# A change to a kernel

A Trainium2 kernel in raw Bass. Each change is traced through the code before it is run; then its result is given, and at the end why.

## The inputs

From the reference program:

~~~python
kernel_name = 'mk_adaln_d1_jaxref_r8_f4a0f6'
~~~

The reference program's inputs, by name, type and shape:

~~~text
L0_attn_x: float32 [2, 1024, 256]
L0_attn_Wq: float32 [256, 2048]
L0_attn_bq: float32 [2048]
L0_attn_Wk: float32 [256, 2048]
L0_attn_bk: float32 [2048]
L0_attn_Wv: float32 [256, 2048]
L0_attn_bv: float32 [2048]
L0_attn_Wo: float32 [2048, 256]
L0_attn_bo: float32 [256]
L0_ffn_wq_gate: int32 [704, 256]
L0_ffn_s_gate: float32 [704]
L0_ffn_wq_up: int32 [704, 256]
L0_ffn_s_up: float32 [704]
L0_ffn_wq_down: int32 [256, 704]
L0_ffn_s_down: float32 [256]
L0_c: float32 [2, 256]
L0_wmod: float32 [256, 1536]
~~~

## The kernel

This version passes the check below. Parts that the changes do not touch are left out, as marked.

~~~python
from contextlib import ExitStack
import numpy as np
import concourse.bass as bass
from concourse import mybir
F32 = mybir.dt.float32
F32R = mybir.dt.float32r
BF16 = mybir.dt.bfloat16
I32 = mybir.dt.int32
ALU = mybir.AluOpType
ACT = mybir.ActivationFunctionType
AX = mybir.AxisListType.X
P = 128
# ... lines 13 to 17 left out
KT = DIM // P
NQ = SEQ // P
NTT = TOK // P
CH = 512
NCH = TOK // CH
HM = (HID + P - 1) // P
HLAST = HID - (HM - 1) * P
FULL = HM - 1
PAIRS = HEADS // 2
UNITS = 2 * BATCH
TILES = UNITS * NQ
SQUARE = 32
EPS = 1e-5
SCALE = DH ** -0.5
WHOLE = 256.0
ZERO_POINT = 128.0
MASKED = -3.0e38
COL_BQ, COL_BK, COL_BV = 0, HEADS, 2 * HEADS
COL_C = 3 * HEADS
COL_SG = COL_C + BATCH * KT
COL_SU = COL_SG + HM
COL_SD = COL_SU + HM
NCOLS = COL_SD + KT
SROWS = NCOLS - COL_SG
MOD_SA, MOD_CA, MOD_SB, MOD_CB, MOD_GA, MOD_GB = (KT * j for j in range(6))
LATE_PAIRS = [(which, p) for p in range(HM // 2) for which in range(2)]
DOWN_PAIRS = HM // 2
GU = 8
GU_F32 = 4
NORMAL_AT = {6: 2}
EARLY_NORMAL_AT = {9: 3}
TURN_AT = {7: (4,), 8: (5,), 13: (6,), 14: (7,)}
LOW_AT = {0: (2,), 1: (3,), 8: (4, 5), 14: (6,), 15: (7,)}
PAUSE_AT = {1: 1}
OUT_TILES = [(2 * n, 2) for n in range(NTT // 2 - 2)] + [(n, 1) for n in range(NTT - 4, NTT)]
ORDER = [0, 7, 1, 6, 2, 5, 3, 4]
P_AT = [0, 1, 9, 11, 0, 3, 9, 13]
P_BLOCKS = 18
ALL_UNITS = PAIRS * UNITS
SIDE = (7, 6, 5)
SIDE_STEPS = [s for s in range(NQ) if ORDER[s] in SIDE]
N_SIDE = len(SIDE)
SIDE_DMAS = P // SQUARE
def has_side(u, step):
    return step in SIDE_STEPS and u != ALL_UNITS - 1
T_GROUPS = [0 if s in SIDE_STEPS else (t + 4) // 4 for s, t in enumerate(ORDER)]
T_UNIT = sum(T_GROUPS)
def first_group(u, step):
    here = T_GROUPS if u != ALL_UNITS - 1 else [(t + 4) // 4 for t in ORDER]
# ... lines 67 to 112 stand in the diff
    TENSOR_PLAN: """turn:6.0- turn:7.0- turn:7.1- make:P0- make:P1- xn2:0 xn2:1 make:W00- make:W01- make:W10- make:W11-
        xn2:2 xn2:3 ffn:0 ffn:1 ffn:2 ffn:3 ffn:4 ffn:5""",
    SCALAR_PLAN: """exp:7- turn:6.0- turn:7.0- turn:7.1- silu_table:0 high:P0- normal:0 normal:1 normal:2 normal:3
        normal:4 normal:5 normal:6 normal:7 high:P1- h2out:0 h2out:1 h2out:2 silu:0 h2out:3 silu:1 gu:0 silu:2 gu:1 silu:3 gu:2
# ... lines 117 to 125 stand in the diff
    plan = last.get(u, {}).get(plan, plan)
    for token in plan.split():
        what, name = token.rstrip("+-").split(":")
        v = u + {"+": 1, "-": -1}.get(token[-1], 0)
        if what == "split":
            which = "QKVO".index(name)
            n = v // UNITS + (which != WO)
            if v % UNITS == (0 if which == WO else 2) and n < PAIRS and v < ALL_UNITS:
                out.append((what, which, n))
        elif name[0] in "LDXB":
            kind = {"L": "late", "D": "down", "X": "width", "B": "bias"}[name[0]]
            out.append((what, v, (kind, int(name[1:] or 0))))
        elif what in ("float", "largest", "moments", "newton", "normal", "ffn", "silu", "gu", "xn", "xout", "xlow",
                      "gates", "bias", "gated", "xn2", "h2out", "silu_table", "mods"):
            out.append((what, v, (int(name),)))
        elif name[0] in "KQ":
            if 1 <= v < ALL_UNITS:
                out.append((what, v, ("qk", v, int(name[0] == "K"), int(name[1]))))
# ... lines 144 to 151 stand in the diff
                out.append((what, v, piece))
        elif v == -1 and name[0] == "P":
            out.append((what, v, ("v", 0, 2 + int(name[1]))))
        elif 0 <= v < ALL_UNITS:
            if name[0] == "P":
                out.append((what, v, ("pv", v, int(name[1]))))
            elif name[0] == "W":
                out.append((what, v, ("wo", v, int(name[1]), int(name[2]))))
            else:
                out.append((what, v, tuple(int(x) for x in name.split("."))))
    return out
FIRST_QK = [("qk", 0, 1, 0), ("qk", 0, 0, 0), ("qk", 0, 1, 1), ("qk", 0, 0, 1)]
FIRST_V = [("v", 0, 0), ("v", 0, 1)]
BEFORE_LOOP = FIRST_QK + FIRST_V + [piece for what, _, piece in unit_plan(TENSOR_PLAN, 0) if what == "make"]
PIECES = FIRST_QK + FIRST_V + [piece for u in range(ALL_UNITS + 1) for what, _, piece in unit_plan(TENSOR_PLAN, u)
                               if what == "make"]
PIECE_AT = {piece: n for n, piece in enumerate(PIECES)}
RANK = {piece: sum(other[0] == piece[0] for other in PIECES[:n]) for piece, n in PIECE_AT.items()}
PER_PASS = {"qk": 4 * UNITS, "v": 2 * UNITS, "pv": 2 * UNITS, "wo": 4 * UNITS, "gate": 0, "bias": 0, "late": 0, "down": 0, "width": 0}
PIECES_PER_PASS = sum(PER_PASS.values())
class Span:
    def __init__(self, first, last, i=None):
        self.i = i
        self.units = range(first, last) if i is None else range(first + UNITS, last + UNITS)
    def work(self, plan):
        return [x for u in self.units for x in unit_plan(plan, u)]
    def count(self, n, per_round):
        return n if self.i is None else self.i * per_round + (n - per_round)
    def pieces(self, piece):
        return self.count(PIECE_AT[piece] + 1, PIECES_PER_PASS)
    def rank(self, piece, more=0):
        return self.count(RANK[piece] + more, PER_PASS[piece[0]])
    def bank(self, piece):
        return PIECE_AT[piece] % 2
    def before(self, piece):
        n = PIECE_AT[piece]
        return PIECES[n - 2] if n >= 2 else None
    def tiles(self, u, step):
        return self.count(u * NQ + step, TILES)
    def passes(self, n):
        return self.count(n, 1)
    def groups(self, u, step, more=0):
        return self.count(u * T_UNIT + first_group(u, step) + more, UNITS * T_UNIT)
    def swaps(self, piece, earlier=0):
        return self.count((RANK[piece] - 4 - earlier) // 2 * 32 + 32, PER_PASS["qk"] // 2 * 32)
    def cosines(self, piece):
        return self.count(RANK[piece] - 3, PER_PASS["qk"])
    def sides(self, u, step, more=0):
        return self.count(u * N_SIDE + sum(s < step for s in SIDE_STEPS) + more, UNITS * N_SIDE)
    def units_done(self, u, each=1):
        return self.count((u + 1) * each, UNITS * each)
def unit_batch(u):
    return u // 2 % BATCH
def build(nc, x, wq, bq, wk, bk, wv, bv, wo, bo, wq_gate, s_gate, wq_up, s_up, wq_down, s_down, c, wmod,
          cos, sin, out):
    with ExitStack() as ctx:
        def sem(name):
            return ctx.enter_context(nc.semaphore(name))
        base = (nc.sbuf_base + 31) // 32 * 32
        KB = 1024
        A_HTH, A_HTL, A_Y = 0, 16 * KB, 32 * KB
        A_QK, A_V, A_PT = 48 * KB, 80 * KB, 112 * KB
        A_W, A_ROPE, A_RAW, A_P, A_SMALL = 148 * KB, 172 * KB, 188 * KB, 194 * KB, 194 * KB + 512 * P_BLOCKS
        A_WO, A_O = A_W + 12 * KB, A_W + 16 * KB
        A_SIDE = nc.sbuf_usable_end // 32 * 32 - base - 14 * KB - 512
        small_at = [A_SMALL]
        def at(name, offset, shape, dt):
            return nc.alloc_sbuf_tensor_at(name, shape, dt, offset=base + offset)
        def small(name, shape, dt):
            size = int(np.prod(shape[1:])) * (2 if dt == BF16 else 4)
            t = at(name, small_at[0], shape, dt)
            small_at[0] += (size + 31) // 32 * 32
            return t
        hT_hi = at("hT_hi", A_HTH, [P, KT, TOK], F32R)
        hT_lo = at("hT_lo", A_HTL, [P, KT, TOK], F32R)
        y = at("y", A_Y, [P, NTT, DIM], F32)
        qk_hi = at("qk_hi", A_QK, [P, 2, 2, SEQ], F32R)
        qk_lo = at("qk_lo", A_QK + 16 * KB, [P, 2, 2, SEQ], F32R)
        qk_cos = at("qk_cos", A_QK + 16 * KB, [P, 2, 2, SEQ], F32)
        v_hi = at("v_hi", A_V, [P, BATCH, NQ, 2 * DH], F32R)
        v_lo = at("v_lo", A_V + 16 * KB, [P, BATCH, NQ, 2 * DH], F32R)
        pT_hi = at("pT_hi", A_PT, [P, NQ + 1, CH], F32R)
        pT_lo = at("pT_lo", A_PT + 18 * KB, [P, NQ + 1, CH], F32R)
        w_hi = at("w_hi", A_W, [P, 3, KT, 2 * DH], F32R)
        w_lo = at("w_lo", A_W + 6 * KB, [P, 3, KT, 2 * DH], F32R)
        wo_hi = at("wo_hi", A_WO, [P, 2, DIM], F32R)
        wo_lo = at("wo_lo", A_WO + 2 * KB, [P, 2, DIM], F32R)
        o_hi = at("o_hi", A_O, [P, 2, CH], F32R)
        o_lo = at("o_lo", A_O + 4 * KB, [P, 2, CH], F32R)
        cos_sb = at("cos_sb", A_ROPE, [P, SEQ], F32)
        sin_sb = at("sin_sb", A_ROPE + 4 * KB, [P, SEQ], F32)
        straight = at("straight", A_ROPE + 8 * KB, [P, 2, CH], F32)
        swapped = at("swapped", A_ROPE + 12 * KB, [P, 2, CH], F32)
        w_raw = at("w_raw", A_RAW, [P, 3, KT, 2 * DH], F32)
        wo_raw = at("wo_raw", A_RAW + 4 * KB, [P, 2, DIM], F32)
# ... lines 247 to 253 stand in the diff
        cols = small("cols", [P, NCOLS], F32)
        bq_s = small("bq_s", [P, HEADS], F32)
        tanh_c = small("tanh_c", [P, BATCH * KT], F32)
        silu_c = small("silu_c", [P, BATCH * KT], F32)
        mod = small("mod", [P, 6 * KT, BATCH], F32)
        sign = small("sign", [P, 2 * KT, BATCH], F32)
        magnitude = small("magnitude", [P, 2 * KT, BATCH], F32)
        bn = small("bn", [P, NTT, 6], F32)
        mv = small("mv", [P, NTT, 2], F32)
        var = small("var", [P, NTT], F32)
        root = small("root", [P, NTT], F32)
        rstd = small("rstd", [P, NTT], F32)
        newton = small("newton", [P, NTT], F32)
        neg_max = small("neg_max", [P, NQ], F32)
        row_sum = small("row_sum", [P, 2, NQ], F32)
        inv_sum = small("inv_sum", [P, 2, NQ], F32)
        assert small_at[0] <= A_SIDE, (small_at[0], A_SIDE)
        x_in = at("x_in", A_QK, [P, NTT, DIM], F32)
        wmod_a = at("wmod_a", A_QK + 24 * KB, [P, KT, 4, DIM], F32)
        xn = at("xn", A_PT, [P, NTT, DIM], F32)
        h32 = at("h32", A_PT + 28 * KB, [P, 4, CH], F32)
        wmod_g = at("wmod_g", A_V + 8 * KB, [P, KT, 2, DIM], F32)
        wo_all = at("wo_all", A_Y, [P, HEADS, DIM], F32)
        straight_b = at("straight_b", A_V + 24 * KB, [P, 2, CH], F32)
        swapped_b = at("swapped_b", A_V + 28 * KB, [P, 2, CH], F32)
        b_rows = at("b_rows", A_P, [3 * HEADS, P], F32)
        c_rows = at("c_rows", A_P + 512, [BATCH * KT, P], F32)
        s_rows = at("s_rows", A_O + 1024, [SROWS, P], F32)
        bo_wide = at("bo_wide", A_O, [P, DIM], F32)
        x2 = at("x2", A_QK, [P, NTT, DIM], F32)
        int_main = [at("int_gate", A_HTH, [P, 4, DIM], I32), at("int_up", A_HTH + 8 * KB, [P, 4, DIM], I32)]
        f_main = [at("f_gate", A_HTH, [P, 4, DIM], F32), at("f_up", A_HTH + 8 * KB, [P, 4, DIM], F32)]
        int_rest = at("int_rest", A_HTL, [P, 2, HM - 4, DIM], I32)
        f_rest = at("f_rest", A_HTL, [P, 2, HM - 4, DIM], F32)
        int_down = at("int_down", A_RAW, [P, KT, HM * P], I32)
        f_down = at("f_down", A_RAW, [P, KT, HM * P], F32)
        wg_hi = at("wg_hi", A_ROPE, [P, KT, 2 * HID], F32R)
        wg_full = [at("gate_full", A_V, [P, KT, HM * P], F32), at("up_full", A_V + 16 * KB, [P, KT, FULL * P], F32)]
        wd_hi = at("wd_hi", A_W, [P, HM, DIM], F32R)
        def late_parts(which, first, size):
# ... lines 294 to 300 left out
        wd_full = at("wd_full", A_QK + 16 * KB, [P, HM, DIM], F32)
        h2_32 = [at("h2_32a", A_HTH + 4 * KB, [P, 2, CH], F32), at("h2_32b", A_HTH + 12 * KB, [P, 2, CH], F32),
                 at("h2_32c", A_V + 8 * KB, [P, 2, CH], F32), at("h2_32d", A_V + 12 * KB, [P, 2, CH], F32)]
        g_row = [at("ga_row", A_V + 22 * KB, [P, BATCH, DIM], F32), at("gb_row", A_QK + 22 * KB, [P, BATCH, DIM], F32)]
        xn2 = [at("xn2_0", A_HTL + 4 * KB, [P, 4, DIM], F32), at("xn2_1", A_HTL + 12 * KB, [P, 4, DIM], F32),
               at("xn2_2", A_V + 24 * KB, [P, 4, DIM], F32), at("xn2_3", A_V + 28 * KB, [P, 4, DIM], F32)]
        gu = [at("gu_a", A_ROPE + 11 * KB, [P, 2, CH], F32), at("gu_b", A_PT + 32 * KB, [P, 2, CH], F32)]
        gu_hi = at("gu_hi", A_PT, [P, GU, CH], F32R)
        gu_lo = at("gu_lo", A_PT + 2 * KB * GU, [P, GU, CH], F32R)
        gated = at("gated", A_ROPE + 11 * KB, [P, DIM], F32)
        silu_g = at("silu_g", A_P + 4 * KB, [P, 2, CH], F32)
        guess = small("guess", [P, NTT], I32)
        shift_x2 = small("shift_x2", [P, NTT], F32)
        largest = small("largest", [P, 7], F32)
        largest_rest, largest_last = largest[:, 2:4], largest[:, 4:6]
# ... lines 316 to 318 left out
        assert small_at[0] <= A_SIDE, (small_at[0], A_SIDE)
# ... lines 320 to 362 left out
        side_written = {t: sem(f"side_written{t}") for t in SIDE}
        side_landed = {t: sem(f"side_landed{t}") for t in SIDE}
        side_hi_ready = {t: sem(f"side_hi_ready{t}") for t in SIDE}
        side_ready = {t: sem(f"side_ready{t}") for t in SIDE}
# ... lines 367 to 458 left out
        def _(sp):
            def load_w(j, n):
# ... lines 461 to 464 left out
                sp.dma_start(w_buffers[j][0], src).then_inc(raw_ready[j], 16)
            def load_x(n):
                sp.dma_start(x_in[:, 4 * n:4 * n + 4, :], x_t[:, 4 * n:4 * n + 4, :]).then_inc(x_ready[n], 16)
            def load_mod(j, part, done):
                sp.dma_start(wmod_a[:, :, j, :], wmod_t[:, :, part, :]).then_inc(done, 16)
            sp.dma_start(c_rows[:, :], c.rearrange("b (k p) -> (b k) p", p=P)).then_inc(c_ready, 16)
            load_x(0)
            load_x(1)
            load_mod(0, 0, wmod_a_ready)
            load_mod(1, 1, wmod_a_ready)
            for n, src in enumerate((bq, bk, bv)):
                sp.dma_start(b_rows[n * HEADS:n * HEADS + HEADS, :], src.rearrange("(h d) -> h d", d=DH))\
                    .then_inc(b_rows_ready, 16)
            load_w(WK, 0)
            load_w(WQ, 0)
            load_x(2)
            load_x(3)
            sp.dma_start(cos_sb[:, :], cos).then_inc(tables_ready, 16)
            sp.dma_start(sin_sb[:, :], sin).then_inc(tables_ready, 16)
            load_w(WV, 0)
            load_mod(2, 3, wmod_b_ready)
            load_mod(3, 4, wmod_b_ready)
            for j, part in enumerate((2, 5)):
                sp.dma_start(wmod_g[:, :, j, :], wmod_t[:, :, part, :]).then_inc(wmod_b_ready, 16)
            sp.wait_ge(zeroed, 1)
            for src, r0 in ((s_gate, 0), (s_up, HM)):
                sp.dma_start(s_rows[r0:r0 + HM - 1, :], src[0:(HM - 1) * P].rearrange("(m p) -> m p", p=P))\
                    .then_inc(s_rows_ready, 16)
                sp.dma_start(s_rows[r0 + HM - 1:r0 + HM, 0:HLAST],
                             src[(HM - 1) * P:HID].rearrange("(a p) -> a p", a=1)).then_inc(s_rows_ready, 16)
            sp.dma_start(s_rows[2 * HM:SROWS, :], s_down.rearrange("(k p) -> k p", p=P)).then_inc(s_rows_ready, 16)
            def swap_halves(ps, piece):
                q = RANK[piece] % 2
                src, dst = rope_buffers(piece)
                sp.wait_ge(straight_ready, ps.rank(piece, 1))
                if RANK[piece] >= 6:
                    sp.nop(nofuse=True)
                    sp.wait_ge(qk_ready, ps.rank(piece, -1))
                half = DH // 2
                for a, b in ((0, half), (half, 0)):
                    sp.dma_start(dst[a:a + half, q, :], src[b:b + half, q, :])\
                        .then_inc(first_swapped[RANK[piece]] if piece in FIRST_QK else swapped_ready[q], 16)
            def move_squares(ps, u, step):
                t = ORDER[step]
                sp.wait_ge(squares_ready, ps.sides(u, step, 1))
# ... lines 510 to 515 stand in the diff
                for j in range(P // SQUARE):
                    sp.dma_start(dst[j * SQUARE:j * SQUARE + SQUARE, :, :], src[j]).then_inc(side_landed[t], 16)
            def run(ps):
                for u in ps.units:
                    n = u // UNITS + 1
                    for what, _, piece in unit_plan(SYNC_PLAN, u):
                        if what == "swap":
                            swap_halves(ps, piece)
                        elif what == "side":
                            move_squares(ps, u, *piece)
                        else:
                            move_back(ps, u, *piece)
                    if n < PAIRS and u % UNITS == 1:
                        for j, shared in ((WK, WK), (WQ, WQ), (WV, WO)):
                            sp.wait_ge(w_ready[shared], ps.passes(n))
                            load_w(j, ps.passes(n))
                    if n < PAIRS and u % UNITS == 2:
                        sp.wait_ge(w_ready[WV], ps.passes(n + 1))
                        load_w(WO, ps.passes(n))
            for piece in FIRST_QK:
                swap_halves(Span(0, 0), piece)
            sp.dma_start(bo_wide[:, :], bo.rearrange("(a n) -> a n", a=1).broadcast_to([P, DIM]))\
                .then_inc(wo_all_ready, 16)
            sp.dma_start(wo_all[:, :, :], wo_t).then_inc(wo_all_ready, 16)
            sp.wait_ge(w_ready[WV], 1)
            load_w(WO, 0)
            run(Span(0, 1))
            with sp.Fori(0, LAST) as i:
                run(Span(1, 1 + UNITS, i))
            sp.wait_ge(piece_made, PIECE_AT[("qk", ALL_UNITS - 3, 0, 1)] + 1)
            for n, src in enumerate((wq_gate, wq_up)):
                sp.dma_start(int_main[n][:, :, :], src[0:4 * P, :].rearrange("(m p) d -> p m d", p=P))\
                    .then_inc(ints_ready[n], 16)
                sp.dma_start(int_rest[:, n, 0, :], src[4 * P:5 * P, :]).then_inc(ints_ready[2], 16)
                sp.dma_start(int_rest[0:HLAST, n, 1, :], src[5 * P:HID, :]).then_inc(ints_ready[2], 16)
            run(Span(ALL_UNITS - 3, ALL_UNITS - 2))
            for j in range(4):
                sp.wait_ge(w_ready[j], PAIRS)
            down_src = wq_down.rearrange("(k p) h -> p k h", p=P)
            sp.dma_start(int_down[:, :, 0:HID], down_src).then_inc(ints_ready[3], 16)
            sp.dma_start(int_down[:, :, HID:HM * P], down_src[:, :, FULL * P:HID]).then_inc(ints_ready[3], 16)
# ... lines 557 to 562 stand in the diff
            sp.wait_ge(scores_ready, ALL_UNITS * NQ)
            load_x2(2)
            load_x2(3)
            for first, size in OUT_TILES:
                sp.wait_ge(out_ready, first + size)
                sp.dma_start(out_t[:, first:first + size, :], y[:, first:first + size, :]).then_inc(stored, 16)
            sp.wait_ge(stored, 16 * len(OUT_TILES))
        @block.gpsimd
        def _(pool):
            pool.memset(s_rows[:, :], 0.0).then_inc(zeroed, 1)
            pool.memset(largest[:, :], 0.0).then_inc(largest_cleared, 1)
            pool.memset(ident[:, :], 0.0).then_inc(pool_chain, 1)
            pool.memset(mask_wide[:, :], 0.0).then_inc(pool_chain, 1)
            pool.wait_ge(pool_chain, 2)
            pool.affine_select(out=ident[:, :], in_=ident[:, :], compare_op=ALU.not_equal, fill=1.0, base=0,
                               pattern=[[-1, P]], channel_multiplier=1).then_inc(consts_ready, 1)
            pool.affine_select(out=mask_wide[:, SEQ - P:SEQ], in_=mask_wide[:, SEQ - P:SEQ], compare_op=ALU.is_ge,
                               fill=MASKED, base=0, pattern=[[-1, P]], channel_multiplier=1).then_inc(mask_ready, 1)
            def w_low(j, n):
                raw, hi, lo = w_buffers[j]
                pool.wait_ge(w_hi_ready[j], n + 1)
                pool.tensor_tensor(lo, raw, hi.bitcast(F32), ALU.subtract).then_inc(w_ready[j], 1)
            def rotate(ps, piece):
                _, unit, which, chunk = piece
                q = RANK[piece] % 2
                pool.wait_ge(swapped_ready[q], ps.swaps(piece))
                at_ = slice(chunk * CH, chunk * CH + CH)
                pool.tensor_tensor(swapped[:, q, :], swapped[:, q, :], sin_sb[:, at_], ALU.mult).then_inc(rotated, 1)
                pool.wait_ge(cos_ready, ps.cosines(piece))
                pool.wait_ge(rotated, ps.rank(piece, 1))
                pool.tensor_tensor(swapped[:, q, :], swapped[:, q, :], qk_cos[:, unit % 2, which, at_], ALU.add).then_inc(qk_sum, 1)
            def qk_low(ps, piece):
                _, unit, which, chunk = piece
                pool.wait_ge(qk_hi_ready, ps.rank(piece, 1))
                hi, lo = qk_at(unit % 2, which, chunk * CH, CH)
                pool.tensor_tensor(lo, swapped[:, RANK[piece] % 2, :], hi.bitcast(F32), ALU.subtract).then_inc(qk_ready, 1)
            def side_low(ps, u, step):
                t = ORDER[step]
                if u == 0:
                    pool.wait_ge(hT_ready, GROUPS4)
                pool.wait_ge(side_hi_ready[t], ps.units_done(u))
                pool.tensor_tensor(turned_at(t, 0, t + 1)(pT_lo).rearrange("p k (i c) -> p k i c", c=SQUARE), from_squares(side_p[t], t)[:, t::-1, :, :],
                                   turned_at(t, 0, t + 1)(pT_hi).bitcast(F32).rearrange("p k (i c) -> p k i c", c=SQUARE),
                                   ALU.subtract).then_inc(side_ready[t], 1)
# ... lines 607 to 613 left out
            def run(ps):
                for what, x, piece in ps.work(POOL_PLAN):
                    if what == "rotate":
                        rotate(ps, piece)
                    elif what == "low":
                        qk_low(ps, piece)
                    elif what == "side":
                        side_low(ps, x, *piece)
                    elif what == "bias":
                        pool.wait_ge(attn_bias_ready, 2)
                        pool.tensor_copy(y[:, 1:NTT, :], y[:, 0, None, :].broadcast_to([P, NTT - 1, DIM])).then_inc(y_added, 1)
                    else:
                        w_low(x, ps.passes(piece))
            run(Span(0, 1))
            with pool.Fori(0, LAST) as i:
                run(Span(1, 1 + UNITS, i))
            run(Span(1 + LAST * UNITS, ALL_UNITS + 1))
# ... lines 631 to 639 left out
            def gate_wo():
                hi, lo = wo_hi[:, 1, :], wo_lo[:, 1, :]
                pool.wait_ge(piece_made, PIECE_AT[("wo", ALL_UNITS - 3, 1, 1)] + 1)
# ... lines 643 to 649 left out
            pool.wait_ge(y_added, 1 + 4 * (ALL_UNITS - 2))
# ... lines 651 to 673 left out
            pool.wait_ge(y_added, 1 + 4 * (ALL_UNITS - 1))
# ... lines 675 to 682 left out
            for n in range(NCH * HM - 2):
# ... lines 684 to 689 left out
                low = gu_lo[:, n % GU, :]
                if size == HLAST:
                    low = gu_hi[HLAST:P, n % GU, :]
                    pool.wait_ge(gu_split, n)
                pool.tensor_tensor(low, gu_at(n, size), gu_hi[0:size, n % GU, :].bitcast(F32), ALU.subtract)\
# ... lines 695 to 698 left out
        def _(act):
# ... lines 700 to 702 left out
            def qk_out(ps, piece):
# ... lines 704 to 710 left out
                act.nop(nofuse=True)
# ... lines 712 to 779 left out
            first = Span(0, 0)
# ... lines 781 to 801 left out
            def turn_out(ps, u, step, j):
                k0, k1 = groups_of(ORDER[step])[j]
                act.wait_ge(turned, ps.groups(u, step, j + 1))
                nc.scalar.activation(
                    turned_at(ORDER[step], k0, k1)(pT_hi),
                    ps_t[:, (first_group(u, step) + j) % 2, 0:(k1 - k0) * P].rearrange("p (k q) -> p k q", q=P),
                    ACT.Copy).then_inc(pT_hi_ready, 1)
            def side_high(ps, u, step):
                t = ORDER[step]
                act.wait_ge(side_landed[t], ps.units_done(u, 16 * SIDE_DMAS))
# ... lines 812 to 815 left out
            def exponentials(ps, u, step):
                t = ORDER[step]
                act.wait_ge(max_ready, ps.tiles(u, step + 1))
                if u * NQ + step > 3:
                    act.wait_ge(turned, ps.groups(*divmod(u * NQ + step - 2, NQ)))
                    if has_side(*divmod(u * NQ + step - 3, NQ)):
# ... lines 822 to 885 left out
            def do(ps, what, x, piece):
                if what == "exp":
# ... lines 888 to 890 left out
                elif what == "side":
                    side_high(ps, x, *piece)
                elif what == "split":
# ... lines 894 to 896 left out
                elif what == "float":
# ... lines 898 to 915 left out
            def run(ps):
                for work in ps.work(SCALAR_PLAN):
                    do(ps, *work)
            run(Span(0, 1))
            with act.Fori(0, LAST) as i:
                run(Span(1, 1 + UNITS, i))
            run(Span(1 + LAST * UNITS, ALL_UNITS + 1))
# ... lines 923 to 935 left out
        def _(dve):
# ... lines 937 to 942 left out
            def norm(src, dst, tiles, tile_ready, done):
                moments(src, tiles, tile_ready)
                reciprocal_roots(tiles)
                normalise(src, dst, tiles, done)
            def moments(src, tiles, tile_ready):
# ... lines 948 to 1011 left out
            def qk_cosine(ps, piece):
# ... lines 1013 to 1016 left out
                dve.nop(nofuse=True)
# ... lines 1018 to 1044 left out
            first = Span(0, 0)
# ... lines 1046 to 1052 left out
            cosine(2)
            qk_add(first, FIRST_QK[2])
            first_low(1)
            v_low(first, ("v", 0, 2))
            cosine(3)
            qk_add(first, FIRST_QK[3])
            first_low(2)
            v_low(first, ("v", 0, 3))
            first_low(3)
            dve.wait_ge(mask_ready, 1)
            def bias_row(ps, piece):
                dve.wait_ge(piece_made, ps.pieces(piece))
                dve.wait_ge(wo_all_ready, 32)
                more = bo_wide[:, :]
                if piece[1] == 1:
                    dve.wait_ge(attn_bias_ready, 1)
                    more = y[:, 0, :]
                nc.vector.tensor_tensor(y[:, 0, :], ps_r[:, ps.bank(piece), 0:DIM], more, ALU.add)\
                    .then_inc(attn_bias_ready, 1)
            def gate_columns():
                gains(1)
                dve.wait_ge(cols_ready, 3)
                gates, scaled = mod[:, MOD_GA:MOD_GB + KT, :], mod[:, MOD_GB:MOD_GB + KT, :]
                nc.vector.tensor_scalar(sign[:, :, :], gates, 0.0, 2.0, ALU.is_ge, ALU.mult)
                link(nc.vector.scalar_tensor_tensor(magnitude[:, :, :], gates, -1.0, gates, ALU.mult, ALU.max))
                link(nc.vector.tensor_scalar(magnitude[:, :, :], magnitude[:, :, :], 0.25, None, ALU.max))
                link(nc.vector.scalar_tensor_tensor(gates, sign[:, :, :], -1.0, magnitude[:, :, :], ALU.add, ALU.mult))
                nc.vector.tensor_tensor(scaled, scaled, cols[:, COL_SD:COL_SD + KT, None].broadcast_to([P, KT, BATCH]),
                                        ALU.mult).then_inc(gates_ready, 1)
            def turn_low(ps, u, step, j):
                t = ORDER[step]
                k0, k1 = groups_of(t)[j]
                if u * T_UNIT + first_group(u, step) + j == 1:
                    dve.wait_ge(hT_ready, GROUPS4)
                dve.wait_ge(pT_hi_ready, ps.groups(u, step, j + 1))
                nc.vector.tensor_tensor(
                    turned_at(t, k0, k1)(pT_lo),
                    ps_t[:, (first_group(u, step) + j) % 2, 0:(k1 - k0) * P].rearrange("p (k q) -> p k q", q=P),
                    turned_at(t, k0, k1)(pT_hi).bitcast(F32), ALU.subtract).then_inc(pT_ready, 1)
            def side_squares(ps, u, step):
                t = ORDER[step]
# ... lines 1094 to 1102 stand in the diff
            def wo_add(ps, piece):
                _, u, chunk, j = piece
                if RANK[piece] == 0:
                    dve.wait_ge(y_added, 1)
                if j == 0:
                    nc.vector.reciprocal(inv_sum[:, u % 2, 4 * chunk:4 * chunk + 4],
                                         row_sum[:, u % 2, 4 * chunk:4 * chunk + 4]).then_inc(inv_ready, 1)
                    dve.wait_ge(inv_ready, ps.count(RANK[piece] // 2 + 1, PER_PASS["wo"] // 2))
                dve.wait_ge(piece_made, ps.pieces(piece))
                total = y
                if u == ALL_UNITS - 1:
                    dve.wait_ge(x2_ready, 3 + chunk)
                    total = x2
                for s in range(2):
                    t = 4 * chunk + 2 * j + s
                    tt = unit_batch(u) * NQ + t
                    ins = nc.vector.scalar_tensor_tensor(
                        total[:, tt, :], ps_r[:, ps.bank(piece), s * DIM:s * DIM + DIM], inv_sum[:, u % 2, t:t + 1],
                        total[:, tt, :], ALU.mult, ALU.add)
                ins.then_inc(y_added, 1)
            def x2_moments(n):
                tiles = range(4 * n, 4 * n + 4)
                if n < 2:
                    dve.wait_ge(x2_ready, n + 1)
                else:
                    dve.wait_ge(y_added, 1 + 4 * (ALL_UNITS - 1) + 2 * (n - 1))
                for t in tiles:
                    last = nc.vector.bn_stats(bn[:, t, :], x2[:, t, :])
                link(last)
                for t in tiles:
                    last = nc.vector.bn_aggr(mv[:, t, :], bn[:, t, :])
                link(last)
                part = slice(tiles[0], tiles[-1] + 1)
                link(nc.vector.tensor_scalar(var[:, part], mv[:, part, 1], EPS, None, ALU.add))
            def x2_roots(n):
                part = slice(4 * n, 4 * n + 8)
                root_of = guess[:, part].bitcast(F32)
                link(nc.vector.tensor_scalar(guess[:, part], var[:, part].bitcast(I32), 1, None, ALU.arith_shift_right))
                link(nc.vector.tensor_scalar(guess[:, part], guess[:, part], -1.0, float(0x5f3759df), ALU.mult, ALU.add))
                for step in range(3):
# ... lines 1143 to 1148 left out
            def row_max(ps, u, step):
                t = ORDER[step]
                dve.wait_ge(scores_ready, ps.tiles(u, step + 1))
                dve.nop(nofuse=True)
# ... lines 1153 to 1156 left out
            def weights_max(which):
                dve.wait_ge(largest_cleared, 1)
                dve.wait_ge(wf_ready[which], 1)
                if which < 2:
                    nc.vector.tensor_reduce(largest[:, which:which + 1], f_main[which][:, :, :].rearrange("p m d -> p (m d)"),
# ... lines 1162 to 1166 left out
                else:
                    link(nc.vector.tensor_reduce(largest[:, 6:7], f_down[:, :, :].rearrange("p k h -> p (k h)"), AX, ALU.max,
                                                 apply_absolute_value=True))
                    nc.vector.tensor_reduce(largest_of[:, :], largest[:, :], AX, ALU.max).then_inc(largest_ready, 1)
# ... lines 1171 to 1187 left out
            def do(ps, what, x, piece):
                if what == "max":
                    row_max(ps, x, *piece)
                elif what == "largest":
# ... lines 1192 to 1194 left out
                elif what == "side":
                    side_squares(ps, x, *piece)
                elif what == "moments":
# ... lines 1198 to 1208 left out
                elif what == "split":
# ... lines 1210 to 1212 left out
            def run(ps):
                for work in ps.work(VECTOR_PLAN):
                    do(ps, *work)
            run(Span(0, 1))
            with dve.Fori(0, LAST) as i:
                run(Span(1, 1 + UNITS, i))
            run(Span(1 + LAST * UNITS, ALL_UNITS + 1))
# ... lines 1220 to 1245 left out
        def _(pe):
# ... lines 1247 to 1257 left out
            def wait_bank(ps, piece):
                old = ps.before(piece)
# ... lines 1260 to 1286 left out
            def make(ps, piece):
# ... lines 1288 to 1307 left out
                elif piece[0] == "pv":
# ... lines 1309 to 1312 left out
                    step = max(s for s in range(NQ) if ORDER[s] // 4 == chunk)
                    pe.wait_ge(pT_ready, ps.groups(u, step + 1))
                    for t in SIDE if chunk == 1 and u != ALL_UNITS - 1 else ():
                        pe.wait_ge(side_ready[t], ps.units_done(u))
# ... lines 1317 to 1354 left out
                else:
# ... lines 1356 to 1360 left out
                    if u == ALL_UNITS - 1 and j == 0 and chunk == 0:
# ... lines 1362 to 1368 left out
            def scores(ps, u, step):
                t = ORDER[step]
# ... lines 1371 to 1382 left out
            def turn(ps, u, step, j):
                t = ORDER[step]
# ... lines 1385 to 1435 left out
            for n, piece in enumerate(FIRST_QK):
                pe.wait_ge(hT_ready, KT * (n // 2) + KT)
                make(Span(0, 0), piece)
            pe.wait_ge(w_ready[WV], 1)
            for piece in FIRST_V:
                make(Span(0, 0), piece)
# ... lines 1442 to 1457 left out
            def do(ps, what, x, piece):
                if what == "scores":
                    scores(ps, x, *piece)
# ... lines 1461 to 1468 left out
                else:
                    make(ps, piece)
            def run(ps):
                for work in ps.work(TENSOR_PLAN):
                    do(ps, *work)
            run(Span(0, 1))
            pe.wait_ge(hT_ready, GROUPS4)
            with pe.Fori(0, LAST) as i:
                run(Span(1, 1 + UNITS, i))
            run(Span(1 + LAST * UNITS, ALL_UNITS))
            def down(n, j, wide_weights):
                pe.wait_ge(gu_split, n * HM + HM)
                if n == 0:
                    pe.wait_ge(y_added, 1 + 4 * ALL_UNITS)
# ... lines 1483 to 1501 left out
            def gate_up(n, wide_weights):
# ... lines 1503 to 1507 left out
                if n < 2:
                    pe.wait_ge(exp_ready, (ALL_UNITS - 1) * NQ + 7 + n)
# ... lines 1510 to 1529 left out
            def chunks(wide_weights):
                ending = Span(ALL_UNITS, ALL_UNITS + 1)
                for what, x, piece in ending.work(TENSOR_PLAN):
# ... lines 1533 to 1561 left out
def rotary_tables():
    inv_freq = np.float32(1.0) / (10000.0 ** (np.arange(0, DH, 2) / DH)).astype(np.float32)
    freqs = np.arange(SEQ, dtype=np.float32)[None, :] * inv_freq[:, None]
    cos = np.cos(freqs.astype(np.float64)).astype(np.float32)
    sin = np.sin(freqs.astype(np.float64)).astype(np.float32)
    return np.concatenate([cos, cos]), np.concatenate([-sin, sin])
# ... lines 1568 to 1570 left out
def kernel(**inputs):
# ... lines 1572 to 1575 left out
    cos, sin = rotary_tables()
    for name, a in [(n, inputs[n]) for n in INPUTS] + [("rotary_cos", cos), ("rotary_sin", sin)]:
# ... lines 1578 to 1584 left out
~~~

## The check

Each version is built for the chip and then run in the instruction-level simulator with its race detector on. The run must end, and the outputs must be finite and agree with the reference within bounds. A version can fail by a data race, a semaphore race, a deadlock, NaN or inf, wrong values, a read of memory that it has not written, or a refusal by the build. The simulator fills memory that was never written with NaN and refuses most reads of bytes that still belong to an earlier tile.

## Change 1, to the kernel above

~~~diff
--- before.py
+++ after.py
@@ -67,46 +67,46 @@
     return sum(here[:step])
 T_TOTAL = (ALL_UNITS - 1) * T_UNIT + first_group(ALL_UNITS - 1, NQ)
 WQ, WK, WV, WO = range(4)
-TENSOR_PLAN = """make:K0+ make:Q0+ scores:0 turn:6.0- turn:7.0- scores:1 scores:2 turn:7.1- make:P0- turn:0.0
-        make:K1+ scores:3 make:Q1+ scores:4 make:P1- make:W00- turn:2.0 scores:5 make:W01- make:W10- turn:4.0
-        scores:6 make:W11- make:V0 scores:7 make:V1"""
+TENSOR_PLAN = """make:K0+ make:Q0+ scores:0 turn:6.0- turn:7.0- scores:1 scores:2 turn:7.1- make:P0- turn:0.0 make:K1+
+        scores:3 make:Q1+ scores:4 make:P1- make:W00- turn:2.0 scores:5 make:W01- make:W10- turn:4.0 scores:6
+        make:W11- make:V0 scores:7 make:V1"""
 SCALAR_PLAN = """out:K0+ exp:7- out:Q0+ turn:6.0- exp:0 side:5- turn:7.0- turn:7.1- split:V exp:1 exp:2 high:P0- turn:0.0
-        high:K0+ out:K1+ high:Q0+ out:Q1+ exp:3 split:K exp:4 split:Q high:K1+ high:P1- turn:2.0 high:Q1+
-        side:1 exp:5 turn:4.0 exp:6 high:V0 side:3 split:O high:V1"""
+        high:K0+ out:K1+ high:Q0+ out:Q1+ exp:3 split:K exp:4 split:Q high:K1+ high:P1- turn:2.0 high:Q1+ side:1
+        exp:5 turn:4.0 exp:6 high:V0 side:3 split:O high:V1"""
 VECTOR_PLAN = """cos:K0+ cos:Q0+ max:0 turn:6.0- max:1 turn:7.0- max:2 turn:7.1- low:P0- side:1 turn:0.0 cos:K1+ max:3
-        cos:Q1+ max:4 side:3 low:P1- sum:W00- turn:2.0 max:5 split:Q sum:W01- sum:W10- turn:4.0 sum:W11- max:6 side:5 low:V0
-        max:7 low:V1"""
-POOL_PLAN = """rotate:K0+ side:5- rotate:Q0+ low:K0+ low:Q0+ split:V rotate:K1+ rotate:Q1+ split:K low:K1+ low:Q1+ side:1
-        side:3 split:O"""
+        cos:Q1+ max:4 side:3 low:P1- sum:W00- turn:2.0 max:5 split:Q sum:W01- sum:W10- turn:4.0 sum:W11- max:6
+        side:5 low:V0 max:7 low:V1"""
+POOL_PLAN = """rotate:K0+ side:5- rotate:Q0+ low:K0+ low:Q0+ split:V rotate:K1+ rotate:Q1+ split:K low:K1+ low:Q1+
+        side:1 side:3 split:O"""
 SYNC_PLAN = """swap:K0+ swap:Q0+ side:1 swap:K1+ swap:Q1+ back:1 side:3 back:3 side:5 back:5"""
 PLANS_0 = {
     TENSOR_PLAN: """make:P0- make:P1- mods:1 scores:0 xn:4 make:K0+ xn:5 scores:1 make:Q0+ xn:6 xn:7 scores:2 scores:3
         make:B0 turn:0.0 make:B1 scores:4 make:K1+ turn:2.0 scores:5 make:Q1+ make:V0
-        turn:4.0 scores:6 make:V1 scores:7""",
+        turn:4.0 scores:6 make:V1 turn:5.0 scores:7 turn:5.1""",
     SCALAR_PLAN: """exp:0 out:K0+ xout:4 xout:5 exp:1 out:Q0+ xout:6 xout:7 exp:2 turn:0.0 exp:3 high:K0+ high:Q0+
-        exp:4 out:K1+ turn:2.0 out:Q1+ side:1 exp:5 turn:4.0 high:V0 high:V1 high:K1+ exp:6 split:O side:3 high:Q1+""",
+        exp:4 out:K1+ turn:2.0 out:Q1+ side:1 exp:5 turn:4.0 high:V0 high:V1 high:K1+ turn:5.0 exp:6 split:O side:3 turn:5.1 high:Q1+""",
     VECTOR_PLAN: """max:0 cos:K0+ max:1 xlow:4 cos:Q0+ xlow:5 max:2 side:1 max:3 xlow:6 xlow:7 turn:0.0 sum:B0 sum:B1
         max:4 gates:0 cos:K1+ turn:2.0 side:3 max:5 cos:Q1+
-        turn:4.0 side:5 max:6 low:V0 low:V1 max:7""",
+        turn:4.0 side:5 max:6 low:V0 low:V1 max:7 turn:5.0 turn:5.1""",
     POOL_PLAN: """rotate:K0+ rotate:Q0+ low:K0+ low:Q0+ rotate:K1+ rotate:Q1+ low:K1+ low:Q1+ side:1 side:3 bias:0 split:O"""}
 PLANS_30 = {
     TENSOR_PLAN: """make:K0+ make:Q0+ scores:0 turn:6.0- turn:7.0- scores:1 scores:2 turn:7.1- make:P0- turn:0.0
         make:K1+ scores:3 make:Q1+ scores:4 make:P1- make:W00- turn:2.0 scores:5 make:W01- make:W10- turn:4.0 make:L0 make:W11-
-        make:L1 scores:6 make:L2 make:L3 scores:7 make:L4 make:L5""",
-    SCALAR_PLAN: """out:K0+ exp:7- out:Q0+ turn:6.0- exp:0 side:5- turn:7.0- turn:7.1- float:3 exp:1 exp:2 high:P0- turn:0.0
+        make:L1 scores:6 make:L2 make:L3 turn:5.0 scores:7 make:L4 turn:5.1 make:L5""",
+    SCALAR_PLAN: """out:K0+ exp:7- out:Q0+ turn:6.0- exp:0 side:5- side:7- turn:7.0- turn:7.1- float:3 exp:1 exp:2 high:P0- turn:0.0
         high:K0+ out:K1+ high:Q0+ out:Q1+ exp:3 exp:4 high:K1+ high:P1- turn:2.0 high:Q1+
-        side:1 exp:5 turn:4.0 out:L0 out:L1 out:L2 out:L3 exp:6 side:3 out:L4 out:L5""",
-    VECTOR_PLAN: """cos:K0+ cos:Q0+ largest:0 max:0 turn:6.0- max:1 turn:7.0- max:2 turn:7.1- low:P0- side:1 turn:0.0 cos:K1+ max:3
+        side:1 exp:5 turn:4.0 out:L0 out:L1 out:L2 turn:5.0 out:L3 exp:6 side:3 turn:5.1 out:L4 out:L5""",
+    VECTOR_PLAN: """cos:K0+ cos:Q0+ side:7- largest:0 max:0 turn:6.0- max:1 turn:7.0- max:2 turn:7.1- low:P0- side:1 turn:0.0 cos:K1+ max:3
         cos:Q1+ max:4 side:3 low:P1- sum:W00- turn:2.0 max:5 sum:W01- sum:W10- largest:1 turn:4.0 max:6 sum:W11- side:5 largest:2 max:7
-       """}
+        turn:5.0 turn:5.1"""}
 PLANS_31 = {
     TENSOR_PLAN: """make:K0+ make:Q0+ scores:0 turn:6.0- turn:7.0- scores:1 scores:2 turn:7.1- make:P0- turn:0.0
         make:P1- scores:3 turn:1.0 make:W00- make:X scores:4 turn:1.1 turn:2.0 make:W01- scores:5 make:D0 turn:3.0
         make:W10- turn:3.1 turn:4.0 make:W11- scores:6 make:D1 turn:5.0 scores:7 make:D2 turn:5.1""",
-    SCALAR_PLAN: """out:K0+ exp:7- turn:6.0- exp:0 out:Q0+ side:5- turn:7.0- turn:7.1- high:P0- turn:0.0 exp:1 exp:2
+    SCALAR_PLAN: """out:K0+ exp:7- turn:6.0- exp:0 out:Q0+ side:5- side:7- turn:7.0- turn:7.1- high:P0- turn:0.0 exp:1 exp:2
         high:P1- turn:1.0 turn:1.1 exp:3 turn:2.0 exp:4 gated:0 out:D0 turn:3.0
         exp:5 turn:3.1 turn:4.0 out:D1 exp:6 turn:5.0 out:D2 turn:5.1""",
-    VECTOR_PLAN: """largest:3 max:0 turn:6.0- turn:7.0- turn:7.1- max:1 low:P0- max:2 turn:0.0 moments:0
+    VECTOR_PLAN: """side:7- largest:3 max:0 turn:6.0- turn:7.0- turn:7.1- max:1 low:P0- max:2 turn:0.0 moments:0
         low:P1- max:3 sum:W00- turn:1.0 width:X max:4 turn:1.1 turn:2.0 sum:W01- max:5 turn:3.0 sum:W10- turn:3.1 turn:4.0
         sum:W11- max:6 max:7 turn:5.0 turn:5.1"""}
 ENDING = {
@@ -117,9 +117,9 @@
         silu:4 gu:3 silu:5 gu:4""",
     VECTOR_PLAN: """turn:6.0- turn:7.0- turn:7.1- moments:1 newton:0 low:P0- low:P1- sum:W00- sum:W01-
         sum:W10- sum:W11- moments:2 ffn:0 ffn:1 moments:3 ffn:2 newton:2 ffn:3 ffn:4 ffn:5"""}
-UNIT_29 = {SCALAR_PLAN: """out:K0+ exp:7- out:Q0+ turn:6.0- exp:0 side:5- turn:7.0- turn:7.1- exp:1 exp:2 high:P0- turn:0.0
+UNIT_29 = {SCALAR_PLAN: """out:K0+ exp:7- out:Q0+ turn:6.0- exp:0 side:5- side:7- turn:7.0- turn:7.1- exp:1 exp:2 high:P0- turn:0.0
         high:K0+ out:K1+ high:Q0+ out:Q1+ exp:3 float:0 exp:4 high:K1+ high:P1- turn:2.0 float:1 high:Q1+
-        side:1 exp:5 turn:4.0 exp:6 high:V0 side:3 float:2 high:V1"""}
+        side:1 exp:5 turn:4.0 exp:6 high:V0 side:3 float:2 turn:5.0 high:V1 turn:5.1"""}
 def unit_plan(plan, u):
     out = []
     last = {0: PLANS_0, ALL_UNITS - 3: UNIT_29, ALL_UNITS - 2: PLANS_30, ALL_UNITS - 1: PLANS_31, ALL_UNITS: ENDING}
@@ -144,8 +144,10 @@
             elif v == ALL_UNITS and what in ("make", "out") and name[1] == "0":
                 out.append((what, v, ("gate", "KQ".index(name[0]))))
         elif what in ("side", "back"):
-            if 0 <= v < ALL_UNITS - 1:
+            if v >= 0 and has_side(v, int(name)):
                 out.append((what, v, (int(name),)))
+        elif what == "turn" and v >= 0 and has_side(v, int(name[0])):
+            continue
         elif name[0] == "V":
             piece = ("v", 2 * (v // UNITS) + 1 + v % UNITS // 2, v % 2 * 2 + int(name[1]))
             if v >= 0 and piece[1] < 2 * PAIRS:
@@ -247,7 +249,7 @@
         probs = at("probs", A_P, [P, P_BLOCKS * P], F32)
         squares = at("squares", A_SIDE, [P, NQ * P], F32)
         side_p = {7: at("side_p7", A_SIDE + 4 * KB, [P, 8 * P], F32), 6: at("side_p6", A_SIDE + 8 * KB, [P, 7 * P], F32),
-                  5: at("side_p5", A_SIDE + 8 * KB + 7 * KB // 2, [P, 6 * P], F32)}
+                  5: at("side_p5", A_SIDE + 8 * KB + 7 * KB // 2, [P, 6 * P], F32), 4: at("side_p4", A_SIDE + 4 * KB, [P, 5 * P], F32)}
         side_out = [nc.dram_tensor(f"side_out{t}", [P, (t + 1) * P], F32).ap() for t in SIDE]
         ident = small("ident", [P, P], F32)
         mask_wide = small("mask_wide", [P, SEQ], BF16)
@@ -510,6 +512,10 @@
                 sp.dma_start(side_out[SIDE.index(t)], squares[:, 0:(t + 1) * P]).then_inc(side_written[t], 16)
             def move_back(ps, u, step):
                 t = ORDER[step]
+                for v, other in ((u, 7), ) if t == 4 else ((u - 1, 4 if t == 7 and 4 in SIDE else t), ):
+                    if v >= 0:
+                        sp.wait_ge(side_ready[other], ps.units_done(v))
+                        sp.nop(nofuse=True)
                 sp.wait_ge(side_written[t], ps.units_done(u, 16))
                 dst = side_p[t][:, 0:(t + 1) * P].rearrange("p (i f) -> p i f", i=P // SQUARE)
                 src = side_out[SIDE.index(t)].rearrange("(i p) (j f) -> j p i f", p=SQUARE, j=P // SQUARE)
@@ -557,6 +563,7 @@
             run(Span(ALL_UNITS - 2, ALL_UNITS - 1))
             def load_x2(n):
                 sp.dma_start(x2[:, 4 * n:4 * n + 4, :], x_t[:, 4 * n:4 * n + 4, :]).then_inc(x2_in_ready[n], 16)
+            run(Span(ALL_UNITS - 1, ALL_UNITS))
             sp.wait_ge(scores_ready, (ALL_UNITS - 1) * NQ)
             load_x2(0)
             load_x2(1)
@@ -1094,9 +1101,7 @@
                 dve.wait_ge(exp_ready, ps.tiles(u, step + 1))
                 v, before = (u, SIDE_STEPS[SIDE_STEPS.index(step) - 1]) if step != SIDE_STEPS[0] else (u - 1, SIDE_STEPS[-1])
                 if v >= 0:
-                    dve.wait_ge(side_landed[ORDER[before]], ps.units_done(v, 16 * SIDE_DMAS))
-                if u > 0:
-                    dve.wait_ge(side_ready[t], ps.units_done(u - 1))
+                    dve.wait_ge(side_written[ORDER[before]], ps.units_done(v, 16))
                 nc.vector.transpose(from_squares(squares, t),
                                     probs[:, P_AT[step] * P:(P_AT[step] + t + 1) * P]
                                     .rearrange("p (k j c) -> p k j c", k=t + 1, c=SQUARE)).then_inc(squares_ready, 1)
~~~

### Trace

1. The hunks in order.
 - Plan strings: the general plans are re-wrapped. `turn:5.0`/`turn:5.1` are added to the plans of units 0, 29 and 30, and `side:7-` to those of 29, 30 and 31.
 - `unit_plan`: the guard for `side`/`back` changes from `0 <= v < ALL_UNITS - 1` to `v >= 0 and has_side(v, int(name))`. Turns on side steps are skipped.
 - `side_p` gains key 4 at A_SIDE + 4 KB.
 - `move_back` waits on `side_ready` before its DMAs.
 - The sync engine runs `Span(ALL_UNITS - 1, ALL_UNITS)` as well.
 - `side_squares` waits on `side_written` of the previous side step instead of `side_landed`, and loses its `side_ready` wait.

2. Constants. `ORDER = [0, 7, 1, 6, 2, 5, 3, 4]` and `SIDE = (7, 6, 5)` give `SIDE_STEPS = [1, 3, 5]`. hT's 16 KB for [P, KT, TOK] fits KT = 2 and TOK = 2048. The names `PLANS_30`, `PLANS_31` and `UNIT_29` for ALL_UNITS - 2, - 1 and - 3 give ALL_UNITS = 32. `has_side(u, step)` is `step in SIDE_STEPS and u != ALL_UNITS - 1`, so it is false only at u = 31 among units at side steps.

3. Do the new turn tokens create work? `turn:5.0` in unit 0 has v = 0 and step 5, so `has_side(0, 5)` is true and `continue` drops it. The same holds in units 29 and 30. In unit 31, `turn:1.0`, `turn:3.0` and `turn:5.0` stay, since `has_side(31, .)` is false. `turn:6.0-` and `turn:7.0-` are not side steps. Turn work is unchanged, in agreement with `T_GROUPS`.

4. Does `side:7-` create work? Step 7 is tile 4, not in `SIDE_STEPS`; has_side is false and the token is dropped. No `side_landed[4]` lookup is reached.

5. `side_p[4]`: 5*128*4 = 2560 bytes inside the 4 KB given to side_p7, with no user. Explicit-offset tensors already overlap here (x_in and qk_hi), so nothing follows from it.

6. WAR on side_p[t]. Pool's side_low and ACT's side_high of unit u-1 read it, and move_back of unit u writes it. For t in 7, 6, 5 the loop yields (u - 1, t), giving `sp.wait_ge(side_ready[t], ps.units_done(u - 1))`. At u = 1, v = 0: inside the loop u is 5 and v is 4, so the value is i*4 + (5 - 4) = 1 at i = 0. Side_low increments side_ready after waiting for side_hi_ready, so both readers are finished.

7. Reuse of `squares`. The DVE's write for step 3 waits side_written[7] at 16*(u+1). That is the full increment of the DMA that reads squares, and it is enough. For step 1 the wait is side_written[5] of unit u-1, which is also complete.

8. Reuse of the DRAM `side_out`. Move_squares(u, t) overwrites what move_back(u-1, t) reads, and the removed waits used to cover that directly. Does anything else? ACT's side_high(u-1, step) waits `side_landed[t]` at 64*u. In ACT order it precedes exp(u, step): side:1 and side:3 stand in unit u-1, and side:5- before exp:5. The DVE waits exp_ready at tiles(u, step + 1) before the transpose, and SP waits squares_ready. That chain orders the write.

9. Semaphore counts. SP waits side_written(u) in move_back before the next increment of that semaphore, and side_landed of unit u is only incremented after side_ready(u-1), past ACT's wait. No two units' increments mix.

10. Does the new SP wait form a cycle? Move_back(u, 7) needs Pool's side:1 of unit u-1, which needs ACT's side:1 of u-1, fed by the DMA of u-1. None of these depends on back:1 of u.

11. The sync engine's new unit 31. `swap:K0+` has v = 32, outside `1 <= v < ALL_UNITS`. The side and back tokens have v = 31, so has_side is false. n = 8 is not below PAIRS = 8. Nothing is emitted.

12. The guard at the remaining unit numbers. The old guard refused v = 31 and everything above. The new one refuses 31 only: `has_side(32, 1)` is `1 in [1, 3, 5] and 32 != 31`, which is true. Does any engine plan unit 32 with a `side` token at v = 32?
 - Tensor, Scalar and Vector at unit 32 use `ENDING`, whose printed strings hold no side token.
 - `ENDING` opens with TENSOR_PLAN, then SCALAR_PLAN, and closes after VECTOR_PLAN. It has no POOL_PLAN entry, so `last.get(u, {}).get(plan, plan)` returns the general POOL_PLAN.
 - Pool's run ends with `run(Span(1 + LAST * UNITS, ALL_UNITS + 1))`, whose last unit is 32.
 - SP stops at unit 31, so it emits none.

13. Walk POOL_PLAN at u = 32. `rotate:K0+` has v = 33 and is refused. `side:5-` has v = 31 and is dropped. `low:` tokens are refused, and the splits need v < ALL_UNITS. `side:1` has v = 32: no earlier branch takes it (name "1" is not in LDXB or KQ, and `side` is not in the listed kinds), so the side branch appends ("side", 32, (1,)). `side:3` is appended likewise. Under the old guard both were dropped.

14. Pool then executes side_low(ps, 32, 1) with t = 7: `pool.wait_ge(side_hi_ready[7], ps.units_done(32))`. Span has i None, so the value is 33. ACT performs side_high for tile 7 once per unit 0..30, 31 times; unit 31 drops side:1. If side_high increments by 1, as the equal count in the earlier units requires, the semaphore stops at 31. No later ACT plan holds a side token, so 33 is never reached.

15. Consequence. Pool's queue blocks before the code after its run, including gate_wo and the `for n in range(NCH * HM - 2)` loop that writes the low parts of gu. Even apart from consumers, Pool itself never finishes. The builder does not need a slot for this; the tensor access is in range, so nothing refuses it earlier. The lookup side_p[7] exists, so no Python error comes first.

16. Weighing. The reorganised waits on squares, side_p and side_out are closed by steps 6 to 10. The widened guard admits a Pool step at unit 32 on every schedule, waiting for 33 where 31 increments exist. The forecast is a hang on the Pool engine near the end of the kernel.

Verdict before the run: it deadlocks (chance of passing: 4 in 100).

### Result

The version deadlocked.

~~~text
DeadlockException: Deadlock detected!
simulate(): machine quiescent with 17 timeline(s) still parked — deadlock:
  core 0 I-1017: parked on SemWait { wait: SyncWait { sync_type: semaphore, id: 158, ant_name: Some("side_hi_ready7"), wait_mode: sem_ge_imm, wait_value: Some(33), wait_reg: None }, receive_overhead_ns: 35 }
  core 0 I-2159: parked on SemWait { wait: SyncWait { sync_type: semaphore, id: 147, ant_name: Some("turned"), wait_mode: sem_ge_imm, wait_value: Some(189), wait_reg: None }, receive_overhead_ns: 8 }
  core 0 I-3418: parked on SemWait { wait: SyncWait { sync_type: semaphore, id: 195, ant_name: Some("x2_ready"), wait_mode: sem_ge_imm, wait_value: Some(1), wait_reg: None }, receive_overhead_ns: 7 }
[cut]
~~~

## Trying a fix

Steps 12 to 14 already found this fault. In the message, I-1017 waits for `side_hi_ready7` at 33, the value of `ps.units_done(32)` in `side_low`. The guard `v >= 0 and has_side(v, int(name))` admits unit 32, so its lost upper bound must return.

~~~diff
--- before.py
+++ after.py
@@ -145,5 +145,5 @@
                 out.append((what, v, ("gate", "KQ".index(name[0]))))
         elif what in ("side", "back"):
-            if v >= 0 and has_side(v, int(name)):
+            if 0 <= v < ALL_UNITS - 1 and has_side(v, int(name)):
                 out.append((what, v, (int(name),)))
         elif what == "turn" and v >= 0 and has_side(v, int(name[0])):
~~~

Pool's plan at unit 32 drops `side:1` and `side:3` again, so Pool reaches `gate_wo` and the code behind it. Steps 1, 3 and 5 of units 0 to 30 are unchanged. The turn guard needs no bound, since no printed plan turns at v = 32. The remaining risk is in the waits moved from `side_landed` to `side_written` and from the DVE to SP; the chain through ACT's `side_landed` wait appears to order them. Chance of passing: 89 in 100.

The patched version passed the check.

The run confirms that the lost bound caused the deadlock and that the moved waits pass the simulator; the patched version was not run on a chip. The patch cures the fault, since Pool's two surplus steps in unit 32 are gone and no wait is loosened. It gives up no overlap and no part of the change. An upper bound inside `has_side` itself is another place to mend. The moved waits were not tested one by one.

## Why change 1 failed

The deciding rule comes from the code: a `wait_ge` needs increments that add up to its value. Before the change, the bound `0 <= v < ALL_UNITS - 1` kept Pool's side steps to the units in which Scalar plans the matching `side_high`, although Pool's last span runs one unit further on the general plan. The Trainium skill's page on debugging hangs names unsatisfiable semaphore waits as a cause of kernel hangs, so a chip would be harmed too; that is not run.

The trace in hindsight. Steps 12 to 14 decided it: the widened guard, the missing POOL_PLAN entry in `ENDING`, and the count that side_high cannot reach.

Step 14 rested on a left-out line, the increment in side_high, and said so by condition; the result settles that the semaphore stays below the value waited for. Step 15 put the block before `gate_wo`, which the parked Pool wait bears out. Steps 6 to 10, on `squares`, side_p and side_out, are supported in the simulator by the patched version, which keeps those waits.

To carry over. When a range guard is replaced by a helper that excludes a single value with `!=`, evaluate the helper at every index each engine's run reaches. Include the extra ending unit, and any engine whose special-case dictionary has no entry and falls back to the general plan.
